# A change to a kernel

A Trainium2 kernel in raw Bass. Each change is traced through the code before it is run; then its result is given, and at the end why.

## The kernel

This version passes the check below. Parts that the changes do not touch are left out, as marked.

~~~python
from contextlib import ExitStack
import numpy as np
import concourse.bass as bass
from concourse import mybir
F32 = mybir.dt.float32
F16 = mybir.dt.float16
BF16 = mybir.dt.bfloat16
U32 = mybir.dt.uint32
ALU = mybir.AluOpType
ACT = mybir.ActivationFunctionType
AX_X = mybir.AxisListType.X
P = 128
S = 64
H = 16
DH = 8
NG = 4
PAIRS = H // 2
TPG = 2
# ... lines 19 to 21 left out
EPS = 1e-5
SCALE = DH ** -0.5
MAX_ROW = 24
E_N = 8
F_N = 512
FC = F_N // P
COLS = ["a_bq", "a_bk", "a_bg", "a_gamma", "a_beta", "x_bq", "x_bk", "x_bv", "ones_row", "k_zero"]
ROWS = ["a_bv", "a_bo", "x_bo", "g1", "b1", "g2", "b2"]
def head_of(g, i):
    return (i % 2) * 8 + 2 * g + i // 2
def shape_constants():
    ident = np.eye(P, dtype=np.float32)
    sel = np.zeros((P, 4, NG, P), np.float32)
    for g in range(NG):
        for i in range(4):
            for d in range(DH):
                src, row = head_of(g, i) * DH + d, 32 * i + d
                sel[src, 0, g, row] = sel[src, 0, g, row + 8] = sel[src, 1, g, row + 16] = 1
                sel[src, 2, g, row] = sel[src, 2, g, row + 16] = sel[src, 3, g, row + 8] = 1
    s = np.arange(P) % S
    diff = np.arange(S)[None, :] - s[:, None]
    decay = np.where(diff >= 0, np.power(np.float32(0.99), diff.astype(np.float32)), 0).astype(np.float32)
    decay = (decay * np.float32(SCALE)).astype(np.float32)
    mask_t = np.where(diff >= 0, 0, -1e30).astype(np.float32)
    mask_s = np.where(diff <= 0, 0, -1e30).astype(np.float32)
# ... lines 47 to 56 stand in the diff
    def mark(self, instruction, idx):
        instruction.then_inc(self.at(idx)[0], self.inc)
        return instruction
    def wait(self, engine, idx):
# ... lines 61 to 80 stand in the diff
    ident_b = sb("ident_b", [P, P], BF16)
    sel_f = sb("sel_f", [P, 4 * NG * P])
    sel = sb("sel", [P, 4, NG, P], F16)
    masks_f = sb("masks_f", [P, 3 * S])
    masks_b = sb("masks_b", [P, 2, S], BF16)
    decay = masks_f[:, 0:S]
    W = sb("W", [P, wmats.shape[0], P])
# ... lines 88 to 93 stand in the diff
    srcT = [sb(f"srcT{p}", [P, 2, GT]) for p in range(2)]
    hilo = [sb(f"hilo{p}", [P, 4, GT], F16) for p in range(2)]
    Qst = [sb(f"Qst{p}", [P, NG, GT], F16) for p in range(2)]
    Kst = [sb(f"Kst{p}", [P, NG, GT], F16) for p in range(2)]
    V32 = [sb(f"V32_{p}", [P, TPG, P]) for p in range(2)]
# ... lines 99 to 103 left out
    P32 = [sb(f"P32_{t}", [P, H, S]) for t in range(2)]
    Plo = [sb(f"Plo{t}", [P, H, S], F16) for t in range(2)]
# ... lines 106 to 111 left out
    y = [sb(f"y{p}", [P, TPG, P]) for p in range(2)]
    st = [sb(f"st{p}", [P, TPG, 6]) for p in range(2)]
    mv = [sb(f"mv{p}", [P, TPG, 2]) for p in range(2)]
    ve = [sb(f"ve{p}", [P, TPG]) for p in range(2)]
# ... lines 116 to 123 stand in the diff
    x1 = nc.dram_tensor("x1_scratch", (T_N, P), F32).ap()
    x2 = nc.dram_tensor("x2_scratch", (T_N, P), F32).ap()
    hd = nc.dram_tensor("h_scratch", (T_N, P), F32).ap()
    ld = event("ld", GPB, 16, 4)
# ... lines 128 to 139 left out
    e_sel = [event(f"sel{j}", GPB) for j in range(2)]
    e_Qs = [event(f"Qs{j}", GPB) for j in range(2)]
    e_Ks = [event(f"Ks{j}", GPB) for j in range(2)]
    e_S = event("S", TPB)
# ... lines 144 to 155 left out
    e_st = event("st", GPB)
    e_mv = event("mv", GPB)
    e_ve = event("ve", GPB)
    e_rs = event("rs", GPB)
# ... lines 160 to 166 left out
    e_y = event("y", GPB)
    e_hn = event("hn", GPB)
    e_hg = event("hg", GPB)
    s_ld = ctx.enter_context(nc.semaphore("s_ld"))
# ... lines 171 to 178 stand in the diff
            e.drain().then_inc(s_bar, 1)
        for e in (pe, dve, act, pool, sp):
            e.wait_ge(s_bar, 5 * barriers[0])
    loads = 0
    for dst, src in ((ident[:, :], const_ident), (sel_f[:, :], const_sel), (masks_f[:, :], const_masks),
                     (W[:, :, :], wmats.rearrange("w p n -> p w n")), (col[:, :], cols),
                     (wg_sb[:, :], wg)):
        sp.dma_start(dst, src).then_inc(s_ld, 16)
        loads += 16
    for n in range(len(ROWS)):
        sp.dma_start(row[:, n, :], rows[n:n + 1, :].broadcast_to([P, P])).then_inc(s_ld, 16)
        loads += 16
    for t in range(2):
        pool.memset(mx[t][:, :, :], 0.0).then_inc(s_set, 1)
    for t in range(4):
        pool.memset(Vh[t][:, :, :, :], 1.0).then_inc(s_set, 1)
# ... lines 195 to 201 stand in the diff
    dve.tensor_copy(ident_b[:, :], ident[:, :]).then_inc(s_set, 1)
    dve.tensor_copy(sel[:, :, :, :].rearrange("p a g n -> p (a g n)"), sel_f[:, :]).then_inc(s_set, 1)
    dve.tensor_copy(masks_b[:, :, :].rearrange("p a n -> p (a n)"), masks_f[:, S:]).then_inc(s_set, 1)
# ... lines 205 to 210 stand in the diff
    def brow(name):
        return row[:, ROWS.index(name), :].unsqueeze(1).broadcast_to([P, TPG, P])
    def attention_phase(kind, src, dst, unused):
        ret, cross, causal = kind == "ret", kind == "cross", kind == "self"
# ... lines 215 to 218 left out
        src_g = src.rearrange("(q t p) d -> q p t d", t=TPG, p=P)
        dst_g = dst.rearrange("(q t p) d -> q p t d", t=TPG, p=P)
        ctx_g = ctxt.rearrange("(q t p) d -> q p t d", t=TPG, p=P)
        kv = 1 if cross else 0
        def dram(ap, idx):
            m, k = idx
            q = m * GPB + k
            return ap[q] if isinstance(q, int) else ap[bass.ds(q, 1)].rearrange("o p t d -> (o p) t d")
        def load(q):
            p = q[1] % 2
            y_before = (q[0], q[1] - 2)
            if causal:
                e_r.wait(sp, (q[0], q[1] - 4))
            else:
                e_xb.wait(sp, (q[0], q[1] - 4))
                e_xT.wait(sp, (q[0], q[1] - 4))
            ld.mark(sp.dma_start(xg[q[1] % 4][:, :, :], dram(src_g, q)), q)
            if cross:
                e_xT.wait(sp, y_before)
                ldc.mark(sp.dma_start(cg[p][:, :, :], dram(ctx_g, q)), q)
        def turn_inputs(q):
# ... lines 240 to 242 left out
            for t in range(TPG):
                i = pe.transpose(bankA[:, t * P:(t + 1) * P], xg[q[1] % 4][:, t, :], ident[:, :])
            if cross:
                ldc.wait(pe, q)
                for t in range(TPG):
                    i = pe.transpose(bankA[:, GT + t * P:GT + (t + 1) * P], cg[p][:, t, :], ident[:, :])
# ... lines 249 to 252 left out
            e_xTs.mark(act.copy(srcT[p][:, 0:n, :].rearrange("p a t -> p (a t)"), bankA[:, 0:n * GT]), q)
            if not causal:
                e_r.wait(pool, (q[0], q[1] - 4))
                ld.wait(pool, q)
                e_xb.mark(pool.tensor_tensor(xb[q[1] % 4][:, :, :], xg[q[1] % 4][:, :, :],
                                               brow("a_bo" if ret else "x_bo"), ALU.add), q)
        def project_qk(q):
# ... lines 260 to 266 left out
            act.activation(hilo[p][:, 0, :], bankB[:, 0:GT], ACT.Identity, bias=column(bq))
            e_hi.mark(act.activation(hilo[p][:, 2, :], bankB[:, GT:2 * GT], ACT.Identity, bias=column(bk)), q)
            e_hi.wait(dve, q)
            dve.scalar_tensor_tensor(out=hilo[p][:, 1, :], in0=bankB[:, 0:GT], scalar=column(bq),
                                     in1=hilo[p][:, 0, :], op0=ALU.add, op1=ALU.subtract)
            e_lo.mark(dve.scalar_tensor_tensor(out=hilo[p][:, 3, :], in0=bankB[:, GT:2 * GT], scalar=column(bk),
                                                 in1=hilo[p][:, 2, :], op0=ALU.add, op1=ALU.subtract), q)
        def project_v(q, free_a):
# ... lines 275 to 288 left out
            if ret:
                e_V.wait(dve, q)
                e_V32.mark(dve.tensor_tensor(V32[p][:, :, :], bankA[:, 0:GT].rearrange("p (t d) -> p t d", t=TPG),
                                               brow("a_bv"), ALU.add), q)
# ... lines 293 to 295 left out
                e_gate.mark(act.activation(GTs[q[1] % 4][:, :], bankA[:, GT:2 * GT], ACT.Sigmoid, bias=column("a_bg")), q)
# ... lines 297 to 328 left out
        def score_tile(n, strips, banks, left, left_at, right, right_at, mask):
# ... lines 330 to 333 left out
            for i in range(4):
                if i >= 2:
                    strips[i - 2].wait(pe, n)
                for g in range(NG):
                    slot = 2 * g + i // 2
                    for b in range(2):
                        inst = pe.matmul(bank[64 * b:64 * b + 64, banks + i % 2, slot * S:(slot + 1) * S],
# ... lines 341 to 346 left out
        def scores_s(n):
# ... lines 348 to 352 left out
            at = (n[1] % TPG) * P
# ... lines 354 to 361 left out
        def turn_maxima(n, free_a):
# ... lines 363 to 369 left out
            at = (n[1] % TPG) * P
# ... lines 371 to 374 left out
        def scores_t(n):
            q, p, t = group_of(n), group_of(n)[1] % 2, n[1] % 2
            at = (n[1] % TPG) * P
# ... lines 378 to 407 left out
        def weighted_sums(n):
# ... lines 409 to 414 left out
            up = upper(t)
# ... lines 416 to 432 left out
            for b in range(2):
                for i2 in range(2):
                    rs_ = slice(64 * i2, 64 * i2 + 64)
# ... lines 436 to 443 left out
        def norm_scalars(q, v, evs, ready):
            p = q[1] % 2
            s1, s2, s3, s4 = evs
# ... lines 447 to 450 left out
            s1.wait(dve, q)
# ... lines 452 to 455 left out
            s2.wait(dve, q)
            s3.mark(dve.tensor_scalar(ve[p][:, :], mv[p][:, :, 1], EPS, None, ALU.add), q)
            s3.wait(pool, q)
# ... lines 459 to 466 left out
        def norm_retained(q):
            last = (q[0], TPG * q[1] + TPG - 1)
            norm_scalars(q, O[q[1] % 2], (e_st, e_mv, e_ve, e_rs), lambda e: e_O.wait(e, last))
            e_OT.wait(dve, (q[0], q[1] - 2))
            normalise(q, On[q[1] % 2], O[q[1] % 2], e_On)
        def turn_result(q, free_b):
# ... lines 473 to 483 left out
            before = (q[0], q[1] - 2)
            if ret:
                e_OTg.wait(dve, before)
# ... lines 487 to 491 left out
                e_out.wait(dve, before)
                e_OTg.mark(dve.tensor_tensor(OTg[p][:, :], OT[p][:, :], GTs[q[1] % 4][:, :], ALU.mult), q)
            else:
                e_out.wait(act, before)
                e_OT.wait(act, q)
                e_OTs.mark(act.activation(OT[p][:, :], bankB[:, 0:GT], ACT.Identity,
                                            bias=column("x_bv" if cross else "k_zero")), q)
# ... lines 499 to 528 left out
        def step(m, k, steps):
# ... lines 530 to 537 left out
            n2, on2 = tile(2)
            n3, on3 = tile(3)
# ... lines 540 to 546 left out
            if not ret and on3:
                scores_t(n3)
            if ret and on2:
                scores_t(n2)
            if not ret and on2:
# ... lines 552 to 555 left out
            if even:
# ... lines 557 to 559 left out
                if not ret and on2:
# ... lines 561 to 565 left out
                if on_q:
                    def free_a(e):
                        e_xTs.wait(e, q)
                        if not ret and on2:
# ... lines 570 to 581 left out
            else:
# ... lines 583 to 593 left out
                if not ret and on2:
# ... lines 595 to 600 left out
                if on_q:
                    def free_a(e):
                        e_Ks[0].wait(e, q)
                        if not ret and on2:
# ... lines 605 to 608 left out
            if ret and on2:
                weights_lo(n2)
            if not ret and on3:
                weights_lo(n3)
        for k in range(TPB):
            step(0, k, k)
        with nc.Fori(1, NB) as m:
            for k in range(TPB):
                step(m, k, None)
        for k in range(TPB):
            step(NB, k, NB * TPB + k)
        for k in (GPB - 2, GPB - 1):
            sto.wait(sp, (NB - 1, k))
# ... lines 622 to 817 stand in the diff
    targets = [x1, x2, hd]
    softmax_only = [e_S, *e_Si, e_mx, e_mT, e_Qm, e_rd]
    self_only = [e_hn, e_hg]
    retention_only = [e_V32, e_gate, e_OTg, e_st, e_mv, e_ve, e_rs, e_On]
    attention_phase("ret", xf, outf if upto == 1 else x1, [ldc, *softmax_only, *self_only])
    if upto >= 2:
        attention_phase("cross", x1, outf if upto == 2 else x2, [*retention_only, *self_only])
    if upto >= 3:
        attention_phase("self", x2, outf if upto == 3 else hd, [ldc, e_xb, *retention_only])
    if upto >= 4:
        moe_phase(hd, x2, outf)
    return ctx, events
def lay_out(inputs):
    a = {k: np.asarray(v) for k, v in inputs.items()}
    A, X, N = (lambda n: a["L0_attn_" + n]), (lambda n: a["L0_xattn_" + n]), (lambda n: a["L0_ffn_" + n])
    ident, sel, masks, ones_row = shape_constants()
    qkv = N("w_qkv")
    wmats = np.stack([A("Wq"), A("Wk"), A("Wv"), A("Wo"), A("Wg"),
                      X("wq_w").T, X("wk_w").T, X("wv_w").T, X("wo_w").T,
                      qkv[:, 0:P], qkv[:, P:2 * P], qkv[:, 2 * P:], N("w_o")])
    cols = np.stack([A("bq"), A("bk"), A("bg"), A("gamma"), A("beta"), X("wq_b"), X("wk_b"), X("wv_b"),
                     ones_row, np.zeros(P, np.float32)], 1)
# ... lines 840 to 846 stand in the diff
    from concourse.bass_utils import run_bass_kernel_spmd as _run
    nc = _bacc.Bacc("TRN2", target_bir_lowering=False, num_devices=1)
    arrays = lay_out(inputs)
    args = {n: nc.dram_tensor(n, a.shape, mybir.dt.from_np(a.dtype), kind="ExternalInput").ap()
            for n, a in arrays.items()}
    out = nc.dram_tensor("out", arrays["x"].shape, F32, kind="ExternalOutput").ap()
    build(nc, **args, out=out)
    r = _run(nc, [arrays], core_ids=[0])
    return r.results[0]["out"]
~~~

## The check

Each version is built for the chip and then run in the instruction-level simulator with its race detector on. The run must end, and the outputs must be finite and agree with the reference within bounds. A version can fail by a data race, a semaphore race, a deadlock, NaN or inf, wrong values, a read of memory that it has not written, or a refusal by the build. The simulator fills memory that was never written with NaN and refuses most reads of bytes that still belong to an earlier tile.

## Change 1, to the kernel above

~~~diff
--- before.py
+++ after.py
@@ -47,10 +47,18 @@
     ones_row = np.zeros(P, np.float32)
     ones_row[MAX_ROW::32] = 1
     return ident, sel.reshape(P, -1), np.concatenate([decay, mask_t, mask_s], 1), ones_row
+def routing_constants(tiles):
+    f, n = np.float32, tiles * P
+    p = np.arange(P)[:, None]
+    ids = 2 * P + np.arange(2)[None, :, None] * n + np.arange(tiles)[None, None] * P + p[:, :, None]
+    return {"const_ids": ids.reshape(P, -1).astype(f), "const_tri": np.triu(np.ones((P, P), f), 1),
+            "const_rev": (E_N - np.arange(E_N, dtype=f))[None], "const_steps": np.arange(tiles, dtype=f)[None] * P,
+            "const_blocks": np.arange(2 * tiles + E_N, dtype=f)[None],
+            "const_trash": (p + P * np.arange(2)[None]).astype(f)}
 class Event:
-    def __init__(self, ctx, nc, name, per_body, inc=1, turns=2):
-        self.sems = [ctx.enter_context(nc.semaphore(f"{name}{r}")) for r in range(turns)]
-        self.turns, self.rounds, self.inc, self.base = turns, per_body // turns, inc, 0
+    def __init__(self, sems, per_body, inc, origin=0):
+        self.sems, self.turns, self.inc, self.origin = sems, len(sems), inc, origin
+        self.rounds = per_body // self.turns
     def at(self, idx):
         m, k = idx
         return self.sems[k % self.turns], m * self.rounds + k // self.turns
@@ -61,20 +69,30 @@
         sem, m = self.at(idx)
         if isinstance(m, int) and m < 0:
             return
-        engine.wait_ge(sem, (m + (self.base + 1)) * self.inc)
-def build(nc, x, ctxt, wmats, cols, rows, const_ident, const_sel, const_masks, const_eid, wg, w1, bb1t, w2, bb2, out, upto=4):
+        engine.wait_ge(sem, m * self.inc + (self.inc + self.origin))
+    def happened(self, bodies):
+        self.origin += bodies * self.rounds * self.inc
+def build(nc, x, ctxt, wmats, cols, rows, const_ident, const_sel, const_masks, const_ids, const_tri, const_rev, const_steps, const_blocks, const_trash, wg, w1, bb1t, w2, bb2, out, upto=4):
     T_N = x.shape[0] * x.shape[1]
     NT = T_N // P
     NQ = NT // TPG
     NB = NT // TPB
     pe, dve, act, pool, sp = nc.tensor, nc.vector, nc.scalar, nc.gpsimd, nc.sync
     ctx = ExitStack()
+    in_ctx = [ctx]
     def sb(name, shape, dt=F32):
-        return ctx.enter_context(nc.sbuf_tensor(name, shape, dt))
-    def event(name, per_body, inc=1, turns=2):
-        e = Event(ctx, nc, name, per_body, inc, turns)
+        return in_ctx[-1].enter_context(nc.sbuf_tensor(name, shape, dt))
+    def event(name, per_body, inc=1, turns=2, fresh=False):
+        for old in free:
+            if not fresh and (old.inc > 1) == (inc > 1) and old.turns == turns:
+                free.remove(old)
+                e = Event(old.sems, per_body, inc, old.origin)
+                break
+        else:
+            e = Event([ctx.enter_context(nc.semaphore(f"{name}{r}")) for r in range(turns)], per_body, inc)
         events.append(e)
         return e
+    free = []
     events = []
     ident = sb("ident", [P, P])
     ident16 = sb("ident16", [P, P], F16)
@@ -88,6 +106,34 @@
     col = sb("col", [P, len(COLS)])
     row = sb("row", [P, len(ROWS), P])
     wg_sb = sb("wg_sb", [P, E_N])
+    MT = 4
+    NS = NT // MT
+    U = 2 * NT
+    NBLK = U + E_N
+    BPB = 4
+    RW = P + 1
+    WW = 2 * F_N + FC + P
+    W1, W2, B1, B2 = 0, F_N, 2 * F_N, 2 * F_N + FC
+    TRASH = 2 * P
+    buf = nc.dram_tensor("block_rows", (NBLK * P, RW), F32).ap()
+    ydst = nc.dram_tensor("expert_rows", (TRASH + 2 * T_N, P), F32).ap()
+    wx = sb("wx", [P, E_N, WW])
+    zeros = sb("zeros", [P, 8 * RW])
+    s_w = ctx.enter_context(nc.semaphore("s_w"))
+    s_fill = ctx.enter_context(nc.semaphore("s_fill"))
+    s_zero = ctx.enter_context(nc.semaphore("s_zero"))
+    ids = sb("ids", [P, 2, NT])
+    tri = sb("tri", [P, P])
+    rev = sb("rev", [P, E_N])
+    steps128 = sb("steps128", [P, NT])
+    blocks_row = sb("blocks_row", [P, NBLK])
+    trash = sb("trash", [P, 2])
+    ones = sb("ones", [P, P])
+    junk = sb("junk", [P, 256])
+    junk_p = sb("junk_p", [P, 64])
+    minus_half = sb("minus_half", [P, TPG])
+    attention_ctx = ExitStack()
+    in_ctx[0] = attention_ctx
     xg = [sb(f"xg{p}", [P, TPG, P]) for p in range(4)]
     cg = [sb(f"cg{p}", [P, TPG, P]) for p in range(2)]
     xb = [sb(f"xb{p}", [P, TPG, P]) for p in range(4)]
@@ -116,8 +162,7 @@
     rstd = [sb(f"rstd{p}", [P, TPG]) for p in range(2)]
     hn = [sb(f"hn{p}", [P, TPG, P]) for p in range(2)]
     hg = [sb(f"hg{p}", [P, TPG, P]) for p in range(2)]
-    junk = sb("junk", [P, 1])
-    minus_half = sb("minus_half", [P, TPG])
+    in_ctx[0] = ctx
     bank = ctx.enter_context(nc.psum_tensor("bank", [P, 8, 512], F32))
     S_BANK, T_BANK, PV_BANK, MA, MB = 0, 2, 4, 6, 7
     bankA, bankB = bank[:, MA, :], bank[:, MB, :]
@@ -171,8 +216,10 @@
     s_set = ctx.enter_context(nc.semaphore("s_set"))
     s_bar = ctx.enter_context(nc.semaphore("s_bar"))
     barriers = [0]
+    carriers = [0, 0]
     def carrier():
-        dve.memset(junk[:, :], 0.0)
+        carriers[0] += 1
+        dve.memset(junk[:, carriers[0]:carriers[0] + 1], 0.0)
     def barrier():
         barriers[0] += 1
         for e in (pe, dve, act, pool, sp):
@@ -195,7 +242,7 @@
     for e in (sto, e_OT, e_OTg, e_out, e_y, e_hn):
         for sem in e.sems:
             pool.sem_inc(sem, e.inc)
-        e.base = 1
+        e.origin = e.inc
     pool.memset(minus_half[:, :], -0.5).then_inc(s_set, 1)
     dve.wait_ge(s_ld, loads)
     dve.tensor_copy(ident16[:, :], ident[:, :]).then_inc(s_set, 1)
@@ -205,6 +252,23 @@
     for e in (pe, act, pool, dve):
         e.wait_ge(s_ld, loads)
         e.wait_ge(s_set, 11)
+    for dst_, src_ in ((wx[:, :, W1:W1 + F_N], w1.rearrange("e d f -> d e f")),
+                       (wx[:, :, B1:B1 + FC], bb1t.rearrange("p (e c) -> p e c", c=FC)),
+                       (wx[:, :, B2:B2 + P], bb2.rearrange("e d -> (e d)").unsqueeze(0).broadcast_to([P, E_N * P])
+                        .rearrange("p (e d) -> p e d", d=P)),
+                       (ids[:, :, :].rearrange("p c t -> p (c t)"), const_ids), (tri[:, :], const_tri),
+                       (rev[:, :], const_rev.broadcast_to([P, E_N])),
+                       (steps128[:, :], const_steps.broadcast_to([P, NT])),
+                       (blocks_row[:, :], const_blocks.broadcast_to([P, NBLK])), (trash[:, :], const_trash)):
+        sp.dma_start(dst_, src_).then_inc(s_w, 16)
+    for e_ in range(E_N):
+        sp.dma_start(wx[:, e_, W2:W2 + F_N].rearrange("f (c d) -> f c d", d=P),
+                     w2[e_].rearrange("(c f) d -> f c d", f=P)).then_inc(s_w, 16)
+    moe_loads = 16 * (9 + E_N)
+    pool.memset(zeros[:, :], 0.0).then_inc(s_zero, 1)
+    sp.wait_ge(s_zero, 1)
+    zero_src = zeros[:, :].unsqueeze(1).broadcast_to([P, NBLK // 8, 8 * RW])
+    sp.dma_start(buf.rearrange("(c p j) w -> p c (j w)", p=P, j=8), zero_src).then_inc(s_fill, 16)
     def column(name):
         k = COLS.index(name)
         return col[:, k:k + 1]
@@ -622,196 +686,394 @@
         barrier()
         for e in events:
             if e not in unused:
-                e.base += NB * e.rounds
-    MT = 4
-    NS = NT // MT
-    w1_sb = sb("w1_sb", [P, E_N, F_N])
-    w2_sb = sb("w2_sb", [P, E_N, FC, P])
-    b1_sb = sb("b1_sb", [P, E_N * FC])
-    b2_sb = sb("b2_sb", [E_N, P])
-    eid = sb("eid", [P, E_N])
-    s_w = ctx.enter_context(nc.semaphore("s_w"))
-    sp.dma_start(w1_sb[:, :, :], w1.rearrange("e d f -> d e f")).then_inc(s_w, 16)
-    sp.dma_start(w2_sb[:, :, :, :], w2.rearrange("e (c f) d -> f e c d", f=P)).then_inc(s_w, 16)
-    sp.dma_start(b1_sb[:, :], bb1t).then_inc(s_w, 16)
-    sp.dma_start(b2_sb[:, :], bb2).then_inc(s_w, 16)
-    sp.dma_start(eid[:, :], const_eid.broadcast_to([P, E_N])).then_inc(s_w, 16)
-    h_t = [sb(f"h_t{p}", [P, MT, P]) for p in range(2)]
-    x_t = [sb(f"x_t{p}", [P, MT, P]) for p in range(2)]
-    hT = sb("hT", [P, MT * P])
-    lg = sb("lg", [P, MT, E_N])
-    top = sb("top", [P, MT, 8])
-    topi = sb("topi", [P, MT, 8], U32)
-    topf = sb("topf", [P, MT, 8])
-    d12 = sb("d12", [P, MT])
-    e12 = sb("e12", [P, MT])
-    s12 = sb("s12", [P, MT])
-    wa = sb("wa", [P, MT])
-    wb = sb("wb", [P, MT])
-    ma = sb("ma", [P, MT, E_N])
-    mb_ = sb("mb_", [P, MT, E_N])
-    wt = sb("wt", [P, MT, E_N])
-    wT = sb("wT", [E_N, MT, P])
-    G = [sb(f"G{p}", [P, FC, MT * P]) for p in range(2)]
-    acc = sb("acc", [P, MT, P])
-    t1 = sb("t1", [P, MT, P])
-    t2 = sb("t2", [P, MT, P])
-    res = [sb(f"res{p}", [P, MT, P]) for p in range(2)]
-    mst = sb("mst", [P, MT, 6])
-    mmv = sb("mmv", [P, MT, 2])
-    mve = sb("mve", [P, MT])
-    mrs = sb("mrs", [P, MT])
-    mh4 = sb("mh4", [P, MT])
+                e.happened(NB)
     def moe_phase(h_src, x_src, dst):
-        hg_, xg_, og_ = (a.rearrange("(q t p) d -> q p t d", t=MT, p=P) for a in (h_src, x_src, dst))
-        ev = {n: [ctx.enter_context(nc.semaphore("m_" + n)), 0, per] for n, per in (
-            ("hT", 1), ("hTs", 1), ("lg", 1), ("lgs", 1), ("dv", 16 + 0), ("ex", 1), ("w", 1), ("wT", 1), ("wTs", 1),
-            ("bb", 1), ("acc0", 1), ("z", E_N * FC), ("g", E_N * FC), ("y", E_N), ("acc", E_N), ("ps", 2), ("fin", 1))}
-        mld = [ctx.enter_context(nc.semaphore(f"m_ld{p}")) for p in range(2)]
-        mst_ = [ctx.enter_context(nc.semaphore(f"m_st{p}")) for p in range(2)]
-        def sig(name, inst, at, last=False):
-            inst.then_inc(ev[name][0], 1)
-            ev[name][1] += 1
-            return (name, ev[name][1])
-        def wait(e, name, m, k):
-            v = m * ev[name][2] + k
-            if isinstance(v, int) and v <= 0:
-                return
-            e.wait_ge(ev[name][0], v)
+        attention_ctx.close()
+        free.extend(events)
+        events.clear()
+        ixd = U32
+        h_t = [sb(f"h_t{p}", [P, MT, P]) for p in range(2)]
+        x_t = [sb(f"x_t{p}", [P, MT, P]) for p in range(2)]
+        ya_t = [sb(f"ya_t{p}", [P, MT, P]) for p in range(2)]
+        yb_t = [sb(f"yb_t{p}", [P, MT, P]) for p in range(2)]
+        hT = [sb(f"hT{p}", [P, MT * P]) for p in range(2)]
+        lg = sb("lg", [P, NT, E_N])
+        lg2 = sb("lg2", [P, NT, E_N])
+        eq = sb("eq", [P, NT, E_N])
+        pr = sb("pr", [P, NT, E_N])
+        m12 = sb("m12", [P, 2, NT])
+        r12 = sb("r12", [P, 2, NT])
+        oh = sb("oh", [P, E_N, 2, NT])
+        spread = sb("spread", [P, E_N, U])
+        slot2 = sb("slot2", [P, E_N, U])
+        tot = sb("tot", [P, E_N])
+        cmp_ = sb("cmp_", [P, E_N, NT])
+        cmpb = sb("cmpb", [P, NBLK, E_N - 1])
+        nb = sb("nb", [P, E_N])
+        pre = [sb(f"pre{j}", [P, 2 * E_N]) for j in range(4)]
+        start = sb("start", [P, E_N])
+        slotf = sb("slotf", [P, U])
+        slots = sb("slots", [P, U], U32)
+        ebf = sb("ebf", [P, NBLK])
+        expert_of = sb("expert_of", [P, NBLK], mybir.dt.int32)
+        d12 = sb("d12", [P, NT])
+        e12 = sb("e12", [P, NT])
+        s12 = sb("s12", [P, NT])
+        wa = sb("wa", [P, NT])
+        wb = sb("wb", [P, NT])
+        hx = [sb(f"hx{p}", [P, 2, RW]) for p in range(4)]
+        ix = [sb(f"ix{p}", [P, 2], ixd) for p in range(4)]
+        xrow = [sb(f"xrow{p}", [P, RW]) for p in range(4)]
+        ix2 = [sb(f"ix2_{p}", [P, 1], ixd) for p in range(4)]
+        hTb = [sb(f"hTb{p}", [P, P]) for p in range(2)]
+        we = [sb(f"we{p}", [P, WW]) for p in range(4)]
+        G = [sb(f"G{p}", [P, FC, P]) for p in range(4)]
+        yo = [sb(f"yo{p}", [P, P]) for p in range(2)]
+        acc = [sb(f"acc{p}", [P, MT, P]) for p in range(2)]
+        xb2 = [sb(f"xb2_{p}", [P, MT, P]) for p in range(2)]
+        t1 = [sb(f"t1_{p}", [P, MT, P]) for p in range(2)]
+        t2 = [sb(f"t2_{p}", [P, MT, P]) for p in range(2)]
+        t3 = [sb(f"t3_{p}", [P, MT, P]) for p in range(2)]
+        res = [sb(f"res{p}", [P, MT, P]) for p in range(2)]
+        mst = [sb(f"mst{p}", [P, MT, 6]) for p in range(4)]
+        mmv = [sb(f"mmv{p}", [P, MT, 2]) for p in range(4)]
+        mve = [sb(f"mve{p}", [P, MT]) for p in range(4)]
+        mrs = [sb(f"mrs{p}", [P, MT]) for p in range(4)]
+        mh4 = sb("mh4", [P, MT])
+        by_tile = h_src.rearrange("(t p) d -> t p d", p=P)
+        by_block = buf.rearrange("(b p) w -> b p w", p=P)
+        def item(ap, i):
+            if isinstance(i, int):
+                return ap[i]
+            letters = " ".join("abcd"[:len(ap.shape) - 2])
+            return ap[bass.ds(i, 1)].rearrange(f"o p {letters} -> (o p) {letters}")
+        def at(idx, per):
+            return idx[0] * per + idx[1]
+        def columns(i, n):
+            return slice(i, i + n) if isinstance(i, int) else bass.ds(i, n)
+        def pool_carrier():
+            carriers[1] += 1
+            return pool.tensor_tensor(junk_p[:, carriers[1]:carriers[1] + 1], minus_half[:, 0:1], minus_half[:, 0:1], ALU.add)
+        def pipeline(per, bodies, depth, step):
+            for k in range(per):
+                step(0, k, k)
+            with nc.Fori(1, bodies) as m:
+                for k in range(per):
+                    step(m, k, None)
+            for k in range(depth):
+                step(bodies, k, bodies * per + k)
+        def over(bodies):
+            barrier()
+            for e_ in events:
+                e_.happened(bodies)
+            free.extend(events)
+            events.clear()
+        def lagged(m, k, steps, lag, total):
+            s = None if steps is None else steps - lag
+            return (m, k - lag), s is None or 0 <= s < total
+        r_ld = event("r_ld", 2, 16)
+        r_hT, r_hTs, r_lg, r_lgs = (event(n, 2) for n in ("r_hT", "r_hTs", "r_lg", "r_lgs"))
+        h_by_step = h_src.rearrange("(q t p) d -> q p t d", t=MT, p=P)
+        x_by_step = x_src.rearrange("(q t p) d -> q p t d", t=MT, p=P)
+        o_by_step = dst.rearrange("(q t p) d -> q p t d", t=MT, p=P)
         pool.memset(mh4[:, :], -0.5).then_inc(s_set, 1)
+        pool.memset(ones[:, :], 1.0).then_inc(s_set, 1)
+        pool.memset(pre[0][:, 0:E_N], 0.0).then_inc(s_set, 1)
+        pool.memset(pre[1][:, 0:E_N], 0.0).then_inc(s_set, 1)
+        pool.memset(pre[2][:, 0:E_N], 0.0).then_inc(s_set, 1)
         for e in (pe, dve, act, pool):
-            e.wait_ge(s_w, 16 * 5)
-            e.wait_ge(s_set, 12)
-        def body(u, half, s):
-            p = half
-            n = [0]
-            def dchain(inst):
-                n[0] += 1
-                inst.then_inc(ev["dv"][0], 1)
-                wait(dve, "dv", s, n[0])
+            e.wait_ge(s_w, moe_loads)
+            e.wait_ge(s_set, 16)
+        def router(m, k, steps):
+            s0, on0 = lagged(m, k, steps, 0, NS)
+            s1, on1 = lagged(m, k, steps, 1, NS)
+            if on0:
+                p = s0[1] % 2
+                before = (s0[0], s0[1] - 2)
+                r_hT.wait(sp, before)
+                r_ld.mark(sp.dma_start(h_t[p][:, :, :], item(h_by_step, at(s0, 2))), s0)
+                r_ld.wait(pe, s0)
+                r_hTs.wait(pe, before)
+                for t in range(MT):
+                    i = pe.transpose(bank[:, p, t * P:(t + 1) * P], h_t[p][:, t, :], ident[:, :])
+                r_hT.mark(i, s0)
+                r_lg.wait(act, before)
+                r_hT.wait(act, s0)
+                r_hTs.mark(act.copy(hT[p][:, :], bank[:, p, :]), s0)
+            if on1:
+                p = s1[1] % 2
+                r_hTs.wait(pe, s1)
+                r_lgs.wait(pe, (s1[0], s1[1] - 2))
+                for t in range(MT):
+                    i = pe.matmul(bank[:, 2 + p, t * E_N:(t + 1) * E_N], hT[p][:, t * P:(t + 1) * P], wg_sb[:, :],
+                                  start=True, stop=True)
+                r_lg.mark(i, s1)
+                r_lgs.wait(dve, (s1[0], s1[1] - 2))
+                r_lg.wait(dve, s1)
                 carrier()
-            wait(sp, "fin", s, -1)
-            src = (lambda a: a[s] if isinstance(s, int) else a[bass.ds(s, 1)].rearrange("o p t d -> (o p) t d"))
-            sp.dma_start(h_t[p][:, :, :], src(hg_)).then_inc(mld[p], 16)
-            sp.dma_start(x_t[p][:, :, :], src(xg_)).then_inc(mld[p], 16)
-            pe.wait_ge(mld[p], (u + 1) * 32)
-            wait(pe, "acc", s, 0)
+                r_lgs.mark(dve.tensor_copy(lg[:, columns(at(s1, 2) * MT, MT), :],
+                                           bank[:, 2 + p, 0:MT * E_N].rearrange("p (t e) -> p t e", e=E_N)), s1)
+        pipeline(2, NS // 2, 1, router)
+        for k in range(2):
+            r_lgs.wait(dve, (NS // 2 - 1, k))
+        over(NS // 2)
+        s_dve = ctx.enter_context(nc.semaphore("s_dve"))
+        s_pe = ctx.enter_context(nc.semaphore("s_pe"))
+        s_act = ctx.enter_context(nc.semaphore("s_act"))
+        n = [0]
+        def chain(inst):
+            n[0] += 1
+            inst.then_inc(s_dve, 1)
+            dve.wait_ge(s_dve, n[0])
+        rev_b = rev[:, :].unsqueeze(1).broadcast_to([P, NT, E_N])
+        for c, src_l in ((0, lg), (1, lg2)):
+            ohv = oh[:, :, c, :].rearrange("p e t -> p t e")
+            chain(dve.tensor_reduce(m12[:, c, :], src_l[:, :, :], AX_X, ALU.max))
+            chain(dve.tensor_tensor(eq[:, :, :], src_l[:, :, :], m12[:, c, :].unsqueeze(2).broadcast_to([P, NT, E_N]),
+                                    ALU.is_equal))
+            chain(dve.tensor_tensor(pr[:, :, :], eq[:, :, :], rev_b, ALU.mult))
+            chain(dve.tensor_reduce(r12[:, c, :], pr[:, :, :], AX_X, ALU.max))
+            chain(dve.tensor_tensor(ohv, rev_b, r12[:, c, :].unsqueeze(2).broadcast_to([P, NT, E_N]), ALU.is_equal))
+            if c == 0:
+                chain(dve.scalar_tensor_tensor(out=lg2[:, :, :], in0=ohv, scalar=-1e30, in1=lg[:, :, :],
+                                               op0=ALU.mult, op1=ALU.add))
+        pe.wait_ge(s_dve, n[0])
+        for e in range(E_N):
+            i = pe.matmul(bank[0:U, 0, e:e + 1], oh[:, e, :, :].rearrange("p c t -> p (c t)"), ones[:, 0:1],
+                          start=True, stop=True)
+        i.then_inc(s_pe, 1)
+        chain(dve.tensor_tensor(d12[:, :], m12[:, 1, :], m12[:, 0, :], ALU.subtract))
+        act.wait_ge(s_dve, n[0])
+        act.activation(e12[:, :], d12[:, :], ACT.Exp).then_inc(s_act, 1)
+        dve.wait_ge(s_pe, 1)
+        chain(dve.tensor_copy(tot[0:U, :], bank[0:U, 0, 0:E_N]))
+        chain(dve.tensor_tensor(spread[0:U, :, :], tri[0:U, 0:U].unsqueeze(1).broadcast_to([U, E_N, U]),
+                                tot[0:U, :].unsqueeze(2).broadcast_to([U, E_N, U]), ALU.mult))
+        pe.wait_ge(s_dve, n[0])
+        pe.matmul(bank[:, 1, 0:E_N], ones[0:U, :], tot[0:U, :], start=True, stop=True).then_inc(s_pe, 1)
+        ohf = oh[:, :, :, :].rearrange("p e c t -> p (e c t)")
+        spf = spread[:, :, :].rearrange("p e u -> p (e u)")
+        half = E_N * U // 2
+        for h in range(2):
+            o = bank[:, 2 + h, 0:half]
+            pe.matmul(o, tri[:, :], ohf[:, h * half:(h + 1) * half], start=True, stop=False)
+            i = pe.matmul(o, ones[0:U, :], spf[0:U, h * half:(h + 1) * half], start=False, stop=True)
+        i.then_inc(s_pe, 1)
+        dve.wait_ge(s_pe, 2)
+        chain(dve.tensor_tensor(cmp_[:, :, :], bank[:, 1, 0:E_N].unsqueeze(2).broadcast_to([P, E_N, NT]),
+                                steps128[:, :].unsqueeze(1).broadcast_to([P, E_N, NT]), ALU.is_gt))
+        chain(dve.tensor_reduce(pre[0][:, E_N:], cmp_[:, :, :], AX_X, ALU.add))
+        for j in range(3):
+            chain(dve.tensor_tensor(pre[j + 1][:, E_N:], pre[j][:, E_N:], pre[j][:, E_N - 2 ** j:2 * E_N - 2 ** j], ALU.add))
+        last = pre[3][:, E_N:]
+        chain(dve.tensor_tensor(nb[:, :], last, pre[0][:, E_N:], ALU.subtract))
+        chain(dve.tensor_scalar(start[:, :], nb[:, :], float(P), None, ALU.mult))
+        dve.wait_ge(s_pe, 3)
+        for h in range(2):
+            es = slice(h * E_N // 2, (h + 1) * E_N // 2)
+            i = dve.tensor_tensor(slot2[:, es, :], bank[:, 2 + h, 0:half].rearrange("p (e u) -> p e u", u=U),
+                                  start[:, es].unsqueeze(2).broadcast_to([P, E_N // 2, U]), ALU.add)
+        chain(i)
+        chain(dve.tensor_tensor(spread[:, :, :], slot2[:, :, :], oh[:, :, :, :].rearrange("p e c t -> p e (c t)"), ALU.mult))
+        chain(dve.tensor_reduce(slotf[:, :], spread[:, :, :].rearrange("p e u -> p u e"), AX_X, ALU.add))
+        chain(dve.tensor_copy(slots[:, :], slotf[:, :]))
+        chain(dve.tensor_tensor(cmpb[:, :, :], last[:, 0:E_N - 1].unsqueeze(1).broadcast_to([P, NBLK, E_N - 1]),
+                                blocks_row[:, :].unsqueeze(2).broadcast_to([P, NBLK, E_N - 1]), ALU.is_le))
+        chain(dve.tensor_reduce(ebf[:, :], cmpb[:, :, :], AX_X, ALU.add))
+        chain(dve.tensor_copy(expert_of[:, :], ebf[:, :]))
+        dve.wait_ge(s_act, 1)
+        chain(dve.tensor_scalar(s12[:, :], e12[:, :], 1.0, None, ALU.add))
+        chain(dve.reciprocal(wa[:, :], s12[:, :]))
+        chain(dve.tensor_tensor(wb[:, :], wa[:, :], e12[:, :], ALU.mult))
+        d_ld = event("d_ld", BPB, 32, 4)
+        d_ix = event("d_ix", BPB, 1, 4)
+        d_sc = event("d_sc", BPB, 32, 4, fresh=True)
+        pool.wait_ge(s_fill, 16)
+        d_go = event("d_go", BPB, 1, 4)
+        def dispatch(m, k, steps):
+            t, on = lagged(m, k, steps, 0, NT)
+            b = k % 4
+            before = (t[0], t[1] - 4)
+            d_sc.wait(sp, before)
+            for c in range(2):
+                sp.dma_start(hx[b][:, c, 0:P], item(by_tile, at(t, BPB))).then_inc(d_ld.at(t)[0], 16)
+            d_sc.wait(dve, before)
+            carrier()
+            dve.tensor_copy(hx[b][:, :, P], ids[:, :, columns(at(t, BPB), 1)].rearrange("p c t -> p (c t)"))
+            sl = slots[:, :].rearrange("p (c t) -> p c t", c=2)
+            d_ix.mark(dve.tensor_copy(ix[b][:, :], sl[:, :, columns(at(t, BPB), 1)].rearrange("p c t -> p (c t)")), t)
+            d_go.wait(pool, before)
+            d_ld.wait(pool, t)
+            pool_carrier()
+            d_ix.wait(pool, t)
+            d_go.mark(pool_carrier(), t)
+            for c in range(2):
+                pool.indirect_dma_start(buf[:, :], bass.IndirectOffsetOnAxis(ix[b][:, c:c + 1], 0), hx[b][:, c, :],
+                                        None).then_inc(d_sc.at(t)[0], 16)
+        pipeline(BPB, NT // BPB, 0, dispatch)
+        for k in range(4):
+            d_sc.wait(sp, (NT // BPB - 1, k))
+        over(NT // BPB)
+        b_ld = event("b_ld", BPB, 16, 4)
+        b_xT, b_xTs, b_we, b_z, b_g, b_y, b_ix, b_yo = (event(n_, BPB) for n_ in
+                                                  ("b_xT", "b_xTs", "b_we", "b_z", "b_g", "b_y", "b_ix", "b_yo"))
+        b_sc = event("b_sc", BPB, 16, fresh=True)
+        b_go = event("b_go", BPB)
+        def expert(m, k, steps):
+            s0, on0 = lagged(m, k, steps, 0, NBLK)
+            s1, on1 = lagged(m, k, steps, 1, NBLK)
+            s3, on3 = lagged(m, k, steps, 3, NBLK)
+            if on3:
+                p, b = s3[1] % 2, s3[1] % 4
+                before = (s3[0], s3[1] - 2)
+                b_g.wait(pe, s3)
+                b_yo.wait(pe, before)
+                for c in range(FC):
+                    i = pe.matmul(bank[:, 4 + p, 0:P], G[b][:, c, :], we[b][:, W2 + c * P:W2 + (c + 1) * P],
+                                  start=c == 0, stop=c == FC - 1)
+                b_y.mark(i, s3)
+                b_sc.wait(dve, before)
+                b_y.wait(dve, s3)
+                b_yo.mark(dve.tensor_tensor(yo[p][:, :], bank[:, 4 + p, 0:P], we[b][:, B2:B2 + P], ALU.add), s3)
+                b_go.wait(pool, before)
+                b_ix.wait(pool, s3)
+                pool_carrier()
+                b_yo.wait(pool, s3)
+                b_go.mark(pool_carrier(), s3)
+                b_sc.mark(pool.indirect_dma_start(ydst[:, :], bass.IndirectOffsetOnAxis(ix2[b][:, :], 0), yo[p][:, :],
+                                                  None), s3)
+            if on0:
+                p, b = s0[1] % 2, s0[1] % 4
+                before = (s0[0], s0[1] - 4)
+                b_xT.wait(sp, before)
+                b_ix.wait(sp, before)
+                b_ld.mark(sp.dma_start(xrow[b][:, :], item(by_block, at(s0, BPB))), s0)
+                b_ld.wait(pe, s0)
+                b_xTs.wait(pe, (s0[0], s0[1] - 2))
+                b_xT.mark(pe.transpose(bank[:, p, 0:P], xrow[b][:, 0:P], ident[:, :]), s0)
+                b_z.wait(act, (s0[0], s0[1] - 2))
+                b_xT.wait(act, s0)
+                b_xTs.mark(act.copy(hTb[p][:, :], bank[:, p, 0:P]), s0)
+                e = dve.value_load(expert_of[0:1, columns(at(s0, BPB), 1)], min_val=0, max_val=E_N - 1)
+                b_y.wait(dve, before)
+                b_g.wait(dve, before)
+                b_yo.wait(dve, before)
+                carrier()
+                b_we.mark(dve.tensor_copy(we[b][:, :], wx[:, bass.ds(e, 1), :].rearrange("p o w -> p (o w)")), s0)
+                b_ld.wait(dve, s0)
+                b_sc.wait(dve, before)
+                b_ix.mark(dve.tensor_scalar(ix2[b][:, :], xrow[b][:, P:P + 1], trash[:, p:p + 1], None, ALU.max), s0)
+            if on1:
+                p, b = s1[1] % 2, s1[1] % 4
+                before = (s1[0], s1[1] - 2)
+                b_xTs.wait(pe, s1)
+                b_we.wait(pe, s1)
+                b_g.wait(pe, before)
+                for c in range(FC):
+                    i = pe.matmul(bank[:, 2 + p, c * P:(c + 1) * P], we[b][:, W1 + c * P:W1 + (c + 1) * P],
+                                  hTb[p][:, :], start=True, stop=True)
+                b_z.mark(i, s1)
+                b_y.wait(act, (s1[0], s1[1] - 4))
+                b_we.wait(act, s1)
+                b_z.wait(act, s1)
+                for c in range(FC):
+                    i = act.activation(G[b][:, c, :], bank[:, 2 + p, c * P:(c + 1) * P], ACT.Gelu_apprx_tanh,
+                                       bias=we[b][:, B1 + c:B1 + c + 1])
+                b_g.mark(i, s1)
+        pipeline(BPB, NBLK // BPB, 3, expert)
+        for k in range(2):
+            b_sc.wait(sp, (NBLK // BPB - 1, BPB - 2 + k))
+        over(NBLK // BPB)
+        f_ld = event("f_ld", 2, 64)
+        f_acc, f_t1, f_t2, f_t3, f_xb, f_res = (event(n_, 2) for n_ in ("g_acc", "g_t1", "g_t2", "g_t3", "g_xb", "g_res"))
+        norms = [[event(f"g_{w_}{j}", 2) for w_ in ("st", "mv", "ve", "rs")] for j in range(2)]
+        f_st_ = event("g_sto", 2, 16)
+        y_by_step = [ydst[TRASH + c * T_N:TRASH + (c + 1) * T_N, :].rearrange("(q t p) d -> q p t d", t=MT, p=P)
+                     for c in range(2)]
+        def scalars(j, s, v, ready):
+            p = s[1] % 2
+            w = 2 * j + p
+            st_, mv_, ve_, rs_ = norms[j]
+            ready(dve)
+            carrier()
             for t in range(MT):
-                i = pe.transpose(bank[:, 0, t * P:(t + 1) * P], h_t[p][:, t, :], ident[:, :])
-            sig("hT", i, s)
-            wait(act, "hT", s, 1)
-            wait(act, "z", s, 0)
-            sig("hTs", act.copy(hT[:, :], bank[:, 0, :]), s)
-            wait(pe, "hTs", s, 1)
+                i = dve.bn_stats(mst[w][:, t, :], v[:, t, :])
+            st_.mark(i, s)
+            st_.wait(dve, s)
+            carrier()
             for t in range(MT):
-                i = pe.matmul(bank[:, 1, t * E_N:(t + 1) * E_N], hT[:, t * P:(t + 1) * P], wg_sb[:, :], start=True, stop=True)
-            sig("lg", i, s)
-            wait(dve, "lg", s, 1)
-            dchain(dve.tensor_copy(lg[:, :, :].rearrange("p t e -> p (t e)"), bank[:, 1, 0:MT * E_N]))
+                i = dve.bn_aggr(mmv[w][:, t, :], mst[w][:, t, :])
+            mv_.mark(i, s)
+            mv_.wait(dve, s)
+            ve_.mark(dve.tensor_scalar(mve[w][:, :], mmv[w][:, :, 1], EPS, None, ALU.add), s)
+            ve_.wait(pool, s)
+            rs_.mark(pool.tensor_tensor(mrs[w][:, :], mve[w][:, :], mh4[:, :], ALU.pow), s)
+        def normed(j, s, o, v):
+            p = s[1] % 2
+            w = 2 * j + p
+            norms[j][3].wait(dve, s)
             for t in range(MT):
-                i = dve.max(top[:, t, :], lg[:, t, :])
-            dchain(i)
-            for t in range(MT):
-                i = dve.max_index(topi[:, t, :], top[:, t, :], lg[:, t, :])
-            dchain(i)
-            dchain(dve.tensor_copy(topf[:, :, :], topi[:, :, :]))
-            i = dve.tensor_tensor(d12[:, :], top[:, :, 1], top[:, :, 0], ALU.subtract)
-            dchain(i)
-            wait(act, "dv", s, n[0])
-            sig("ex", act.activation(e12[:, :], d12[:, :], ACT.Exp), s)
-            wait(dve, "ex", s, 1)
-            dchain(dve.tensor_scalar(s12[:, :], e12[:, :], 1.0, None, ALU.add))
-            dchain(dve.reciprocal(wa[:, :], s12[:, :]))
-            dchain(dve.tensor_tensor(wb[:, :], wa[:, :], e12[:, :], ALU.mult))
-            eb = eid[:, :].unsqueeze(1).broadcast_to([P, MT, E_N])
-            dchain(dve.tensor_tensor(ma[:, :, :], eb, topf[:, :, 0:1].broadcast_to([P, MT, E_N]), ALU.is_equal))
-            dchain(dve.tensor_tensor(mb_[:, :, :], eb, topf[:, :, 1:2].broadcast_to([P, MT, E_N]), ALU.is_equal))
-            dchain(dve.tensor_tensor(ma[:, :, :], ma[:, :, :], wa[:, :].unsqueeze(2).broadcast_to([P, MT, E_N]), ALU.mult))
-            dchain(dve.tensor_tensor(mb_[:, :, :], mb_[:, :, :], wb[:, :].unsqueeze(2).broadcast_to([P, MT, E_N]), ALU.mult))
-            sig("w", dve.tensor_tensor(wt[:, :, :], ma[:, :, :], mb_[:, :, :], ALU.add), s)
-            wait(dve, "w", s, 1)
-            wait(pe, "w", s, 1)
-            for t in range(MT):
-                i = pe.transpose(bank[0:E_N, 1, t * P:(t + 1) * P], wt[:, t, :], ident[:, :])
-            sig("wT", i, s)
-            wait(act, "wT", s, 1)
-            sig("wTs", act.copy(wT[:, :, :].rearrange("p t n -> p (t n)"), bank[0:E_N, 1, :]), s)
-            wait(pe, "wTs", s, 1)
-            for t in range(MT):
-                i = pe.matmul(bank[:, 1, t * P:(t + 1) * P], wT[:, t, :], b2_sb[:, :], start=True, stop=True)
-            sig("bb", i, s)
-            wait(dve, "bb", s, 1)
-            sig("acc0", dve.tensor_tensor(acc[:, :, :], bank[:, 1, :].rearrange("p (t d) -> p t d", t=MT), h_t[p][:, :, :], ALU.add), s)
-            wait(dve, "acc0", s, 1)
-            def up(e):
-                for c in range(FC):
-                    j = e * FC + c
-                    wait(pe, "g", s, j - 2 + 1)
-                    if j == 0:
-                        wait(pe, "hTs", s, 1)
-                    zb = 2 + j % 2
-                    sig("z", pe.matmul(bank[:, zb, :], w1_sb[:, e, c * P:(c + 1) * P], hT[:, :], start=True, stop=True), s)
-                    wait(act, "z", s, j + 1)
-                    if c == 0:
-                        wait(act, "y", s, e - 1)
-                    sig("g", act.activation(G[e % 2][:, c, :], bank[:, zb, :], ACT.Gelu_apprx_tanh, bias=b1_sb[:, j:j + 1]), s)
-            def down(e):
-                wait(pe, "g", s, (e + 1) * FC)
-                wait(pe, "acc", s, e - 1)
-                yb = 4 + e % 2
+                i = dve.tensor_scalar(o[:, t, :], v[:, t, :], mmv[w][:, t, 0:1], mrs[w][:, t:t + 1],
+                                      ALU.subtract, ALU.mult)
+            return i
+        def br(name):
+            return row[:, ROWS.index(name), :].unsqueeze(1).broadcast_to([P, MT, P])
+        def combine(m, k, steps):
+            s0, on0 = lagged(m, k, steps, 0, NS)
+            s1, on1 = lagged(m, k, steps, 1, NS)
+            s2, on2 = lagged(m, k, steps, 2, NS)
+            if on0:
+                p = s0[1] % 2
+                before = (s0[0], s0[1] - 2)
+                f_xb.wait(sp, before)
+                at0 = at(s0, 2)
+                for d_, s_ in ((h_t, h_by_step), (x_t, x_by_step), (ya_t, y_by_step[0]), (yb_t, y_by_step[1])):
+                    sp.dma_start(d_[p][:, :, :], item(s_, at0)).then_inc(f_ld.at(s0)[0], 16)
+            if on2:
+                p = s2[1] % 2
+                f_st_.wait(dve, (s2[0], s2[1] - 2))
+                f_res.mark(normed(1, s2, res[p], t3[p]), s2)
+                f_res.wait(act, s2)
+                f_st_.mark(act.dma_start(item(o_by_step, at(s2, 2)), res[p][:, :, :]), s2)
+            if on1:
+                p = s1[1] % 2
+                before = (s1[0], s1[1] - 2)
+                f_t2.wait(dve, before)
+                f_t1.mark(normed(0, s1, t1[p], acc[p]), s1)
+                f_t3.wait(pool, before)
+                f_t1.wait(pool, s1)
+                f_t2.mark(pool.tensor_tensor(t2[p][:, :, :], t1[p][:, :, :], br("g2"), ALU.mult), s1)
+            if on0:
+                p = s0[1] % 2
+                before = (s0[0], s0[1] - 2)
+                f_t1.wait(dve, before)
+                f_ld.wait(dve, s0)
+                carrier()
+                at0 = at(s0, 2) * MT
                 for t in range(MT):
-                    for c in range(FC):
-                        i = pe.matmul(bank[:, yb, t * P:(t + 1) * P], G[e % 2][:, c, t * P:(t + 1) * P], w2_sb[:, e, c, :],
-                                      start=c == 0, stop=c == FC - 1)
-                sig("y", i, s)
-                wait(dve, "y", s, e + 1)
-                if e:
-                    wait(dve, "acc", s, e)
+                    i = dve.scalar_tensor_tensor(out=acc[p][:, t, :], in0=ya_t[p][:, t, :], scalar=wa[:, columns(at0 + t, 1)],
+                                                 in1=h_t[p][:, t, :], op0=ALU.mult, op1=ALU.add)
+                f_half.mark(i, s0)
+                f_half.wait(dve, s0)
                 for t in range(MT):
-                    i = dve.scalar_tensor_tensor(out=acc[:, t, :], in0=bank[:, yb, t * P:(t + 1) * P], scalar=wt[:, t, e:e + 1],
-                                                 in1=acc[:, t, :], op0=ALU.mult, op1=ALU.add)
-                sig("acc", i, s)
-            up(0)
-            for e in range(E_N):
-                if e + 1 < E_N:
-                    up(e + 1)
-                down(e)
-            wait(dve, "acc", s, E_N)
-            def norm(o, v, k):
-                for t in range(MT):
-                    i = dve.bn_stats(mst[:, t, :], v[:, t, :])
-                dchain(i)
-                for t in range(MT):
-                    i = dve.bn_aggr(mmv[:, t, :], mst[:, t, :])
-                dchain(i)
-                dchain(dve.tensor_scalar(mve[:, :], mmv[:, :, 1], EPS, None, ALU.add))
-                wait(pool, "dv", s, n[0])
-                sig("ps", pool.tensor_tensor(mrs[:, :], mve[:, :], mh4[:, :], ALU.pow), s)
-                wait(dve, "ps", s, k)
-                for t in range(MT):
-                    i = dve.tensor_scalar(o[:, t, :], v[:, t, :], mmv[:, t, 0:1], mrs[:, t:t + 1], ALU.subtract, ALU.mult)
-                return i
-            def br(name):
-                return row[:, ROWS.index(name), :].unsqueeze(1).broadcast_to([P, MT, P])
-            dchain(norm(t1, acc, 1))
-            dchain(dve.tensor_tensor(t2[:, :, :], t1[:, :, :], br("g2"), ALU.mult))
-            dchain(dve.tensor_tensor(t1[:, :, :], t2[:, :, :], br("b2"), ALU.add))
-            dchain(dve.tensor_tensor(t2[:, :, :], t1[:, :, :], x_t[p][:, :, :], ALU.add))
-            if not (isinstance(u, int) and u == 0):
-                dve.wait_ge(mst_[p], u * 16)
-            sig("fin", norm(res[p], t2, 2), s)
-            wait(act, "fin", s, 1)
-            act.dma_start(src(og_), res[p][:, :, :]).then_inc(mst_[p], 16)
-            ev["dv"][2] = n[0]
-        ev["dv"][2] = 22
-        for half in range(2):
-            body(0, half, half)
-        with nc.Fori(1, NS // 2) as u:
-            for half in range(2):
-                body(u, half, u * 2 + half)
-        assert ev["dv"][2] == 22, ev["dv"][2]
-        for p in range(2):
-            sp.wait_ge(mst_[p], 16 * (NS // 2))
+                    i = dve.scalar_tensor_tensor(out=acc[p][:, t, :], in0=yb_t[p][:, t, :], scalar=wb[:, columns(at0 + t, 1)],
+                                                 in1=acc[p][:, t, :], op0=ALU.mult, op1=ALU.add)
+                f_acc.mark(i, s0)
+                f_acc.wait(pool, s0)
+                f_t3.wait(pool, before)
+                f_xb.mark(pool.tensor_tensor(xb2[p][:, :, :], x_t[p][:, :, :], br("b2"), ALU.add), s0)
+                scalars(0, s0, acc[p], lambda e: f_acc.wait(e, s0))
+            if on1:
+                p = s1[1] % 2
+                f_xb.wait(dve, s1)
+                f_t2.wait(dve, s1)
+                f_res.wait(dve, (s1[0], s1[1] - 2))
+                f_t3.mark(dve.tensor_tensor(t3[p][:, :, :], t2[p][:, :, :], xb2[p][:, :, :], ALU.add), s1)
+                scalars(1, s1, t3[p], lambda e: f_t3.wait(e, s1))
+        f_half = event("g_half", 2)
+        pipeline(2, NS // 2, 2, combine)
+        for k in range(2):
+            f_st_.wait(sp, (NS // 2 - 1, k))
     xf = x.rearrange("b s d -> (b s) d")
     ctxt = ctxt.rearrange("b s d -> (b s) d")
     outf = out.rearrange("b s d -> (b s) d")
@@ -840,7 +1102,7 @@
     rows = np.stack([A("bv"), A("bo"), X("wo_b"), N("g1"), N("b1"), N("g2"), N("b2")])
     c = np.ascontiguousarray
     return {"x": a["x"], "ctxt": a["ctx_1024"], "wmats": c(wmats), "cols": c(cols), "rows": c(rows),
-            "const_ident": ident, "const_sel": sel, "const_masks": masks, "const_eid": np.arange(E_N, dtype=np.float32)[None], "wg": N("wg"),
+            "const_ident": ident, "const_sel": sel, "const_masks": masks, **routing_constants(a["x"].shape[0] * S // P), "wg": N("wg"),
             "w1": N("w1"), "bb1t": c(N("bb1").reshape(E_N * FC, P).T), "w2": N("w2"), "bb2": N("bb2")}
 def kernel(**inputs):
     import concourse.bacc as _bacc
~~~

### Trace

1. Hunks, in order.
 - Constants: `routing_constants` adds ids, strict upper `tri`, rev, steps, blocks, trash.
 - `Event`: `base` becomes `origin`, counted in raw semaphore units; `happened` is added; `event` may take semaphores from `free`.
 - Buffers: `wx`, `zeros`, routing constants, `junk` [P,256] and `junk_p` [P,64] are added; the attention buffers go into `attention_ctx`.
 - `carrier` uses one column per call. `e.origin = e.inc` replaces `base = 1`.
 - Loads on `s_w`, zero fill of `buf` on `s_fill`.
 - `moe_phase` is rewritten: router, routing arithmetic, dispatch, expert, combine. `lay_out` passes the constants.

2. Event arithmetic. Old wait: (m+base+1)·inc. New: m·inc+inc+origin. `happened` adds bodies·rounds·inc, which equals base·inc. For the pre-raised events, origin = inc is the actual value. The two are the same number. A reused pair starts at the old origin, so the first new mark brings it to origin+inc, as waited. `d_ld` has inc 32 and receives two 16s; `f_ld` has 64 and receives four. `d_sc` and `b_sc` are fresh. Whether every self-phase event outside `unused` is marked lies partly in lines left out.

3. Does `f_ld` take the GpSimd-raised pair of `b_sc`? The search runs from the front of `free`, where older two-turn DMA events such as `sto` come before it. Values agree for the older pair that it takes, because origin travels with the pair.

4. Loads: nine plus eight transfers give 272 = `16 * (9 + E_N)`. `s_set`: 11, then `mh4`, `ones`, three `pre` give 16, as waited. `sp.wait_ge(s_zero, 1)` precedes the read of `zeros`, and `pool.wait_ge(s_fill, 16)` precedes every scatter. With NT = 64, NBLK = 136 and c = 17, so all 136·128 rows are filled.

5. Buffer reuse. `attention_ctx.close()` follows the barrier of the self phase, and stores are waited by `sto.wait(sp, ...)`. New tiles over that space are first written after it. Persistent tiles stay in `ctx`, opened before. Removed w1, w2, G and the rest took about 74 KB beside attention; `wx` (36,992 B) and `zeros` (4,128 B) take less. The MoE set of about 112 KB stands without attention's, so space is no issue.

6. Router, NS steps, banks p and 2+p. Transpose waits `r_hTs` of s-2, act waits `r_lg` of s-2 before `hT[p]`, the logits matmul waits `r_lgs` of s-2. `h_t[p]` reload waits `r_hT`. The last two `r_lgs` are waited by DVE before `lg` is reduced.

7. Routing values. `rev` = 8-e picks the first maximum; `oh` masks it by -1e30 for the second. `tri` as lhsT gives the sum over p<q, an exclusive rank; `spread` adds totals of earlier columns. Both accumulate in bank 2+h with start then stop, half = 4U = 512 columns, one bank exactly. Block counts come from totals > 0,128,..., a ceiling. Shifts read 7:15, 6:14, 4:12, whose low halves are the zeroed `pre[0..2]`. `last <= b` over seven experts gives 0..7. Slots are unique.

8. Waits there: PE increments `s_pe` three times, and DVE waits 1, 2, 3 before banks 0, 1, 2/3. `spread` is rewritten after `s_pe` 3, so the matmul has read it. `e12` is read after `s_act`. Every DVE result passes through `chain`; the unchained first half of `slot2` precedes the second on strict FIFO DVE.

9. Dispatch, tile 0: SP loads `hx[0]` columns 0..127 twice, DVE writes column 128 and `ix[0]`. Pool waits `d_ld` at its origin plus 32 and `d_ix`, then scatters twice. Tile 4 (m=1,k=0) waits `d_sc` at 32 on SP and DVE before rewriting. Last: SP waits all four turns. Scatters in flight hit distinct rows, since slots are unique. The Trainium skill warns that duplicates in one indirect DMA lose data; none exist here.

10. Expert blocks. Padding rows carry id 0; max with `trash[:, p]` gives p+128·parity, unique within a DMA. Do two blocks of equal parity write trash together? Block s waits `b_sc` of s-2 on DVE before `yo`, and pool waits `b_yo`: ordered. Real ids start at 256, above trash.

11. Expert lifetimes, step 4: on3 handles block 1, on0 block 4. `we[0]` is overwritten after `b_y`, `b_g`, `b_yo` of block 0: covers W2, W1 and B1, B2. `xrow[0]` waits `b_xT` and `b_ix`. `ix2[0]` waits `b_sc` of block 0, issued in step 3. `G` waits `b_y` of s-4; banks p, 2+p, 4+p wait `b_xTs`, `b_g`, `b_yo` of s-2. `hTb[p]` waits `b_z`. Epilogue: steps 136..138 run blocks 133..135. Final SP waits cover k=2,3, both parities.

12. Does `b_sc` for s0-4 mix with s0-2 on one semaphore? The scatter of s0-2 is issued after `b_yo` of it, itself after `b_sc` of s0-4. One in flight per semaphore.

13. Combine. Loads wait `f_xb` of s-2, which pool marks after `f_acc`, so `h_t`, `ya_t`, `yb_t`, `x_t` are free. `acc` waits `f_t1`; the second product waits `f_half`, defined before the pipeline runs. `t1`/`t2`/`t3`/`xb2`/`res` wait `f_t2`, `f_t3`, `f_res`, `f_t3`, `f_st_` of s-2. `mrs` of j=1 is rewritten after `f_res`. Pool waits `f_t3` of s-2, marked one step earlier: no cycle. All ydst rows read have been written, each token once per choice.

14. Carriers. `junk_p`: dispatch 16, expert 2+8+6 = 16, total 32 under 64. `junk`: MoE takes about forty; attention's calls are in lines left out, so 256 cannot be checked fully.

15. Operands: the `value_load` from `expert_of` follows a chained copy; GpSimd touches SBUF only; register-held `wa[:, columns(...)]` as a pointer scalar depends on the builder, which the Trainium skill does not say.

16. Weighing: no unordered access or wrong count is visible. The riskiest access is the trash-row scatter, closed by `b_sc.wait(dve, before)` ahead of `yo`. Residual risk lies in unseen carriers, builder handling of register offsets and the detector's view of indirect writes. The forecast is that it passes.

Verdict before the run: it passes the check (chance of passing: 75 in 100).

### Result

The version passed the check.

## Why change 1 passed

A near version failed with a data race:

~~~text
PsumBankConflict: PSUM bank conflict (core 0): Activation READ(bank) and the earlier PE WRITE(bank) both use PSUM bank 2, partitions 0-31, and nothing orders them: the earlier instruction is PE instruction #22963 and engine Activation is only synchronized with PE instructions through #22960.
Prior Instruction I-10458 :  PE Matmult out=[dt.float32@bank_set+1408:[[4096, 128], [1, 128]]] in=[dt.float32@hTb0_set:[[128, 128], [1, 128]], dt.float32@we0_set+384:[[1156, 128], [1, 128]]] start_tensor_calc=True stop_tensor_calc=True tile_size=(128, 128) tile_position=(0, 0)  update:S[Ks10]++1
[cut]
~~~

From that version to this one (the hunks that bear on the fault; 6 others are left out):

~~~diff
--- before.py
+++ after.py
@@ -918,22 +918,39 @@
         b_xT, b_xTs, b_we, b_z, b_g, b_y, b_ix, b_yo = (event(n_, BPB) for n_ in
                                                   ("b_xT", "b_xTs", "b_we", "b_z", "b_g", "b_y", "b_ix", "b_yo"))
-        b_zc = [event(f"b_z{c}", BPB) for c in range(FC)]
-        b_sc = event("b_sc", BPB, 16)
+        b_sc = event("b_sc", BPB, 16, fresh=True)
         b_go = event("b_go", BPB)
         def expert(m, k, steps):
             s0, on0 = lagged(m, k, steps, 0, NBLK)
             s1, on1 = lagged(m, k, steps, 1, NBLK)
-            s2, on2 = lagged(m, k, steps, 2, NBLK)
+            s3, on3 = lagged(m, k, steps, 3, NBLK)
+            if on3:
+                p, b = s3[1] % 2, s3[1] % 4
+                before = (s3[0], s3[1] - 2)
+                b_g.wait(pe, s3)
+                b_yo.wait(pe, before)
+                for c in range(FC):
+                    i = pe.matmul(bank[:, 4 + p, 0:P], G[b][:, c, :], we[b][:, W2 + c * P:W2 + (c + 1) * P],
+                                  start=c == 0, stop=c == FC - 1)
+                b_y.mark(i, s3)
+                b_sc.wait(dve, before)
+                b_y.wait(dve, s3)
+                b_yo.mark(dve.tensor_tensor(yo[p][:, :], bank[:, 4 + p, 0:P], we[b][:, B2:B2 + P], ALU.add), s3)
+                b_go.wait(pool, before)
+                b_ix.wait(pool, s3)
+                pool_carrier()
+                b_yo.wait(pool, s3)
+                b_go.mark(pool_carrier(), s3)
+                b_sc.mark(pool.indirect_dma_start(ydst[:, :], bass.IndirectOffsetOnAxis(ix2[b][:, :], 0), yo[p][:, :],
+                                                  None), s3)
             if on0:
-                p = s0[1] % 2
-                b = s0[1] % 4
-                before = (s0[0], s0[1] - 2)
-                b_xT.wait(sp, (s0[0], s0[1] - 4))
-                b_ix.wait(sp, (s0[0], s0[1] - 4))
+                p, b = s0[1] % 2, s0[1] % 4
+                before = (s0[0], s0[1] - 4)
+                b_xT.wait(sp, before)
+                b_ix.wait(sp, before)
                 b_ld.mark(sp.dma_start(xrow[b][:, :], item(by_block, at(s0, BPB))), s0)
                 b_ld.wait(pe, s0)
-                b_xTs.wait(pe, before)
+                b_xTs.wait(pe, (s0[0], s0[1] - 2))
                 b_xT.mark(pe.transpose(bank[:, p, 0:P], xrow[b][:, 0:P], ident[:, :]), s0)
-                b_zc[FC - 1].wait(act, before)
+                b_z.wait(act, (s0[0], s0[1] - 2))
                 b_xT.wait(act, s0)
                 b_xTs.mark(act.copy(hTb[p][:, :], bank[:, p, 0:P]), s0)
@@ -954,33 +971,15 @@
                 b_g.wait(pe, before)
                 for c in range(FC):
-                    b_zc[c].mark(pe.matmul(bank[:, 2 + p, c * P:(c + 1) * P], we[p][:, W1 + c * P:W1 + (c + 1) * P],
-                                           hTb[p][:, :], start=True, stop=True), s1)
-                b_y.wait(act, before)
+                    i = pe.matmul(bank[:, 2 + p, c * P:(c + 1) * P], we[b][:, W1 + c * P:W1 + (c + 1) * P],
+                                  hTb[p][:, :], start=True, stop=True)
+                b_z.mark(i, s1)
+                b_y.wait(act, (s1[0], s1[1] - 4))
                 b_we.wait(act, s1)
+                b_z.wait(act, s1)
                 for c in range(FC):
-                    b_zc[c].wait(act, s1)
-                    i = act.activation(G[p][:, c, :], bank[:, 2 + p, c * P:(c + 1) * P], ACT.Gelu_apprx_tanh,
-                                       bias=we[p][:, B1 + c:B1 + c + 1])
+                    i = act.activation(G[b][:, c, :], bank[:, 2 + p, c * P:(c + 1) * P], ACT.Gelu_apprx_tanh,
+                                       bias=we[b][:, B1 + c:B1 + c + 1])
                 b_g.mark(i, s1)
-            if on2:
-                p = s2[1] % 2
-                before = (s2[0], s2[1] - 2)
-                b_g.wait(pe, s2)
-                b_yo.wait(pe, before)
-                for c in range(FC):
-                    i = pe.matmul(bank[:, 4 + p, 0:P], G[p][:, c, :], we[p][:, W2 + c * P:W2 + (c + 1) * P],
-                                  start=c == 0, stop=c == FC - 1)
-                b_y.mark(i, s2)
-                b_sc.wait(dve, before)
-                b_y.wait(dve, s2)
-                b_yo.mark(dve.tensor_tensor(yo[p][:, :], bank[:, 4 + p, 0:P], we[p][:, B2:B2 + P], ALU.add), s2)
-                b_go.wait(pool, before)
-                b_ix.wait(pool, s2)
-                pool_carrier()
-                b_yo.wait(pool, s2)
-                b_go.mark(pool_carrier(), s2)
-                b_sc.mark(pool.indirect_dma_start(ydst[:, :], bass.IndirectOffsetOnAxis(ix2[p][:, :], 0), yo[p][:, :],
-                                                  None), s2)
-        pipeline(BPB, NBLK // BPB, 2, expert)
+        pipeline(BPB, NBLK // BPB, 3, expert)
         for k in range(2):
             b_sc.wait(sp, (NBLK // BPB - 1, BPB - 2 + k))
~~~

The tightest place is the handover of PSUM bank `2 + p` from PE to ScalarE in the expert phase. Four matmuls write the four column ranges of one bank, and four activations read them. Here only the last matmul is marked, `b_z.mark(i, s1)`, and `b_z.wait(act, s1)` stands before the first activation. MATMULs complete in program order, so that count covers all four writes.

The near version marked each matmul on its own `b_zc[c]` and waited `b_zc[c].wait(act, s1)` inside the activation loop. ScalarE could then read column range 0 while PE still wrote the later ranges of the same bank. The message shows this: an Activation read of bank 2 against a PE write whose inputs are `hTb0_set` and `we0_set+384`. The 384 is `c * P` for c = 3, the last matmul, while ScalarE is synchronized three PE instructions back, #22960 against #22963, which is c = 0. The offset 1408 is 2·512 + 384, the same range.

The deciding rule comes from the message and the Trainium skill's page on PSUM: guard by bank and quadrant, not by address. The other edits (among them four `we`, `G` and `ix2` buffers, lag 3, `fresh=True`) are not tied to this message; what each prevents is not run.

On a chip. No chip run of this version is shown, and a pass in the simulator leaves that open.

The trace in hindsight. The forecast was right. Step 11 covers the expert banks but checks only their reuse, "banks p, 2+p, 4+p wait `b_xTs`, `b_g`, `b_yo` of s-2"; it never quotes `b_z.wait(act, s1)`, the line that closes the real risk. The final step calls the trash-row scatter the riskiest access, which the near run does not show.

Step 12 is sound: the scatter of s0-2 is issued after its `b_yo`, itself after `b_sc.wait(dve, before)` on s0-4. Step 9's count of 32 for tile 4 is right too, because `fresh=True` gives `d_sc` origin 0.

Steps 2 and 14 rested on left-out lines, step 15 on builder behaviour. The pass settles those doubts for the checker.

To carry over. When several matmuls fill column ranges of one PSUM bank and another engine reads them, check that the reader waits for the last write to that bank before its first read, not for each range separately.
